# A change to a kernel

A Trainium2 kernel in Tile for eight cores. Each change is traced through the code before it is run; then its result is given, and at the end why.

## The inputs

From the reference program:

~~~python
kernel_name = 'mk_prb_d1_jaxref_r8_a4b6ab'
~~~

The reference program's inputs, by name, type and shape, before any split over the cores:

~~~text
L0_attn_hidden_states: bfloat16 [4, 256, 256]
L0_attn_w_qkv: bfloat16 [256, 8192]
L0_attn_w_z: bfloat16 [256, 4096]
L0_attn_w_b: bfloat16 [256, 32]
L0_attn_w_a: bfloat16 [256, 32]
L0_attn_w_out: bfloat16 [4096, 256]
L0_attn_conv_w: bfloat16 [8192, 4]
L0_attn_dt_bias: bfloat16 [32]
L0_attn_A_log: bfloat16 [32]
L0_attn_norm_weight: bfloat16 [128]
L0_ffn_router_w: bfloat16 [256, 8]
L0_ffn_w1: bfloat16 [8, 256, 1024]
L0_ffn_w2: bfloat16 [8, 512, 256]
L0_ffn_w_gate: bfloat16 [256, 1024]
L0_ffn_w_up: bfloat16 [256, 1024]
L0_ffn_w_down: bfloat16 [1024, 256]
~~~

## The kernel

This version passes the check below.

~~~python
import numpy as np
import ml_dtypes
import concourse.bass as bass
import concourse.tile as tile
from concourse import mybir
from concourse.kernels.custom_comms import mesh
A = mybir.AluOpType
AF = mybir.ActivationFunctionType
BF = mybir.dt.bfloat16
F32 = mybir.dt.float32
CORES = ("core_a", "core_b", "hbm")
def input_shard_spec():
    return {
        "L0_attn_w_z": (None, CORES),
        "L0_attn_w_b": (None, CORES),
        "L0_attn_w_a": (None, CORES),
        "L0_attn_w_out": (CORES, None),
        "L0_attn_dt_bias": (CORES,),
        "L0_attn_A_log": (CORES,),
        "L0_ffn_w1": (CORES, None, None),
        "L0_ffn_w2": (CORES, None, None),
        "L0_ffn_w_gate": (None, CORES),
        "L0_ffn_w_up": (None, CORES),
        "L0_ffn_w_down": (CORES, None),
    }
def bc(ap, axis, n):
    shape = list(ap.shape)
    shape[axis] = n
    return ap.broadcast_to(shape)
def _consts():
    p = np.arange(128)[:, None]
    f = np.arange(128)[None, :]
    ident = (p == f).astype(np.float32)
    sl = (p > f).astype(np.float32)
    u = (p <= f).astype(np.float32)
    neg = np.where(f < p, -30000.0, 0.0)
    nstr = np.where(f > p, -1.0, 0.0)
    c = np.arange(64)[None, :]
    q = p % 64
    ic = (q == c).astype(np.float32)
    bdn = np.where((c > q) & (c // 32 == q // 32), -1.0, 0.0)
    return np.concatenate([ident, sl, u, np.tile(neg, (1, 4)), nstr, ic, bdn], axis=1).astype(ml_dtypes.bfloat16)
def kernel(tc: tile.TileContext, ins: dict, outs: list) -> None:
    nc = tc.nc
    V, S, P, T = nc.vector, nc.scalar, nc.gpsimd, nc.tensor
    out = outs[0]
    g = lambda n: ins["L0_" + n]
    x_in = g("attn_hidden_states")
    groups = [list(range(8))]
    cdram = nc.inline_tensor(_consts(), name="cmasks")
    low_np = (np.arange(8)[None, :] < np.arange(8)[:, None]).astype(ml_dtypes.bfloat16)
    lowdram = nc.inline_tensor(np.ascontiguousarray(low_np), name="lowmask")
    with tc.sbuf_pool(name="sb", bufs=1) as sb, tc.sbuf_pool(name="wk", bufs=2) as wk, \
            tc.psum_pool(name="pa", bufs=2) as pap, tc.psum_pool(name="pg", bufs=4) as pgp, \
            tc.psum_pool(name="pf", bufs=2) as pfp:
        def pa(dtype=F32):
            return pap.tile([128, 512 if dtype == F32 else 1024], dtype, name="pa", tag="pa")
        def pg(dtype=F32):
            return pgp.tile([128, 512 if dtype == F32 else 1024], dtype, name="pg", tag="pg")
        def pf(dtype=F32):
            return pfp.tile([128, 512 if dtype == F32 else 1024], dtype, name="pf", tag="pf")
        turn = [0]
        def evx():
            turn[0] += 1
            return "AADAD"[turn[0] % 5] == "A"
        def evac(e, out, in_):
            (S.copy if e else V.tensor_copy)(out=out, in_=in_)
        act_groups = [[]]
        def grouped(**kw):
            ins_ = S.activation(**kw).ins
            if len(act_groups) > 1:
                for e in act_groups[-2]:
                    tc.add_manual_dep(ins_, e.name, mybir.DependencyInfo(mybir.DependencyClass.NoSync, mybir.DependencyReason.DATA), reason="table order")
            act_groups[-1].append(ins_)
        def expln(**kw):
            grouped(**kw)
        def silu(out, in_):
            grouped(out=out, in_=in_, func=AF.Silu)
        last_wave = [None]
        def mmw(*a, **kw):
            last_wave[0] = T.matmul(*a, **kw).ins
        def evacn(e, out, in_):
            if e:
                S.activation(out=out, in_=in_, func=AF.Copy, scale=-1.0)
            else:
                V.tensor_scalar(out=out, in0=in_, scalar1=-1.0, scalar2=None, op0=A.mult)
        kt = lambda ap: ap.rearrange("(k p) c -> p k c", p=128)
        xs = sb.tile([128, 8, 256], BF, name="xs", tag="xs")
        xv = x_in[:, :, :].rearrange("b (h p) d -> p (b h) d", p=128)
        nc.sync.dma_start(out=xs[:, 0:4, :], in_=xv[:, 0:4, :])
        nc.scalar.dma_start(out=xs[:, 4:8, :], in_=xv[:, 4:8, :])
        cm = sb.tile([128, 3 * 128 + 512 + 256], BF, name="cm")
        nc.scalar.dma_start(out=cm[:], in_=cdram[:, :])
        ident, SL, U = cm[:, 0:128], cm[:, 128:256], cm[:, 256:384]
        NEG4, NSTR, IC, BDN = cm[:, 384:896], cm[:, 896:1024], cm[:, 1024:1088], cm[:, 1088:1152]
        wsm = sb.tile([128, 2, 17], BF, name="wsm")
        dtA = sb.tile([128, 2, 4], BF, name="dtA")
        P.dma_start(out=dtA[:, 0, :], in_=bc(g("attn_dt_bias")[:].rearrange("(o c) -> o c", o=1), 0, 128))
        P.dma_start(out=dtA[:, 1, :], in_=bc(g("attn_A_log")[:].rearrange("(o c) -> o c", o=1), 0, 128))
        nc.sync.dma_start(out=wsm[:, :, 9:13], in_=kt(g("attn_w_a")[:, :]))
        nc.sync.dma_start(out=wsm[:, :, 13:17], in_=kt(g("attn_w_b")[:, :]))
        pid = nc.sync.partition_id()
        wqkv, cwd = g("attn_w_qkv"), g("attn_conv_w")
        wqk = sb.tile([128, 2, 2, 256], BF, name="wqk")
        wv_ = sb.tile([128, 2, 512], BF, name="wv_")
        cw = sb.tile([128, 8, 4], BF, name="cw")
        for q in range(2):
            nc.sync.dma_start(out=wqk[:, :, q, :], in_=kt(wqkv[:, bass.ds(pid * 256 + 2048 * q, 256)]))
        for q in range(2):
            nc.sync.dma_start(out=cw[:, 2 * q:2 * q + 2, :], in_=cwd[bass.ds(pid * 256 + 2048 * q, 256), :].rearrange("(t p) j -> p t j", p=128))
        nc.sync.dma_start(out=wsm[:, :, 0:8], in_=kt(g("ffn_router_w")[:, :]))
        nc.sync.dma_start(out=wsm[:, :, 8:9], in_=kt(g("ffn_router_w")[:, bass.ds(pid, 1)]))
        lowm = sb.tile([128, 8], BF, name="lowm")
        nc.sync.dma_start(out=lowm[:], in_=bc(lowdram[bass.ds(pid, 1), :], 0, 128))
        nc.sync.dma_start(out=wv_[:], in_=kt(wqkv[:, bass.ds(pid * 512 + 4096, 512)]))
        nc.sync.dma_start(out=cw[:, 4:8, :], in_=cwd[bass.ds(pid * 512 + 4096, 512), :].rearrange("(t p) j -> p t j", p=128))
        wz = sb.tile([128, 2, 512], BF, name="wz")
        nc.sync.dma_start(out=wz[:], in_=kt(g("attn_w_z")[:, :]))
        w1 = sb.tile([128, 2, 1024], BF, name="w1")
        nc.sync.dma_start(out=w1[:], in_=g("ffn_w1")[0, :, :].rearrange("(k p) c -> p k c", p=128))
        wga, wup = sb.tile([128, 2, 128], BF, name="wga"), sb.tile([128, 2, 128], BF, name="wup")
        nc.sync.dma_start(out=wga[:], in_=kt(g("ffn_w_gate")[:, :]))
        nc.sync.dma_start(out=wup[:], in_=kt(g("ffn_w_up")[:, :]))
        w2 = sb.tile([128, 4, 256], BF, name="w2")
        nc.sync.dma_start(out=w2[:], in_=g("ffn_w2")[0, :, :].rearrange("(k p) c -> p k c", p=128))
        wdn = sb.tile([128, 256], BF, name="wdn")
        nc.sync.dma_start(out=wdn[:], in_=g("ffn_w_down")[:, :])
        wo = sb.tile([128, 4, 256], BF, name="wo")
        nc.sync.dma_start(out=wo[:], in_=kt(g("attn_w_out")[:, :]))
        nw = sb.tile([128, 1], BF, name="nw")
        nc.sync.dma_start(out=nw[:], in_=g("attn_norm_weight")[:].rearrange("(p o) -> p o", o=1))
        xo = sb.tile([128, 2, 128], BF, name="xo")
        nc.sync.dma_start(out=xo[:], in_=x_in[:, :, :].rearrange("(b e) s d -> b s e d", e=2)[bass.ds(pid // 4, 1), bass.ds(((pid // 2) % 2) * 128, 128), :, bass.ds((pid % 2) * 128, 128)].rearrange("b p e d -> (b p) e d"))
        S.preload_act_table_set("natural_log_exp_and_others")
        ones = sb.tile([128, 128], BF, name="ones")
        V.memset(ones[:], 1.0)
        mhalf = sb.tile([128, 16], F32, name="mhalf")
        V.memset(mhalf[:], -0.5)
        phalf = sb.tile([128, 16], F32, name="phalf")
        V.memset(phalf[:], 0.5)
        mx = sb.tile([128, 8, 4, 260], BF, name="mx")
        V.memset(mx[:, :, :, 0:4], 0.0)
        TTF = [sb.tile([128, 4, 4, 128], BF, name=f"TTF{c}") for c in range(2)]
        warm = pa()
        for _ in range(12):
            T.matmul(warm[:].rearrange("p (h i) -> p h i", h=4), lhsT=ones[:], rhs=bc(ones[:].unsqueeze(1), 1, 4), start=True, stop=True)
        st = sb.tile([128, 8, 6], F32, name="st")
        mv = sb.tile([128, 8, 2], F32, name="mv")
        rstd = sb.tile([128, 8], F32, name="rstd")
        nmr = sb.tile([128, 8], F32, name="nmr")
        epsc = sb.tile([128, 1], F32, name="epsc")
        V.memset(epsc[:], 1e-5)
        xn = sb.tile([128, 8, 256], BF, name="xn", tag="xn")
        xrT = sb.tile([128, 2, 1024], BF, name="xrT", tag="xrT")
        xnT = sb.tile([128, 2, 1024], BF, name="xnT")
        for hf in range(2):
            for k in range(2):
                pt = pg(BF)
                for t in range(4):
                    T.transpose(pt[:, t * 128:(t + 1) * 128], xs[:, hf * 4 + t, k * 128:(k + 1) * 128], ident)
                S.copy(out=xrT[:, k, hf * 512:(hf + 1) * 512], in_=pt[:, 0:512])
        for hf in range(2):
            hs = slice(4 * hf, 4 * hf + 4)
            for t in range(4 * hf, 4 * hf + 4):
                V.bn_stats(out=st[:, t, :], in_=xs[:, t, :])
                V.bn_aggr(out=mv[:, t, :], in_=st[:, t, :])
            expln(out=rstd[:, hs], in_=mv[:, hs, 1], func=AF.Ln, bias=epsc[:])
            expln(out=rstd[:, hs], in_=rstd[:, hs], func=AF.Exp, scale=-0.5)
            V.scalar_tensor_tensor(out=nmr[:, hs], in0=mv[:, hs, 0], scalar=-1.0, in1=rstd[:, hs], op0=A.mult, op1=A.mult)
            for t in range(4 * hf, 4 * hf + 4):
                V.tensor_scalar(out=xn[:, t, :], in0=xs[:, t, :], scalar1=rstd[:, t:t + 1], scalar2=nmr[:, t:t + 1], op0=A.mult, op1=A.add)
            for k in range(2):
                pt = pg(BF)
                for t in range(4):
                    T.transpose(pt[:, t * 128:(t + 1) * 128], xn[:, hf * 4 + t, k * 128:(k + 1) * 128], ident)
                evac(k, xnT[:, k, hf * 512:(hf + 1) * 512], pt[:, 0:512])
        ps = pa()
        for t in range(8):
            for k in range(2):
                T.matmul(ps[:, t * 17:(t + 1) * 17], lhsT=xrT[:, k, t * 128:(t + 1) * 128], rhs=wsm[:, k, :], start=(k == 0), stop=(k == 1))
        cs_ps = pa()
        for k in range(2):
            T.matmul(cs_ps[:, 0:17], lhsT=ones[:], rhs=wsm[:, k, :], start=(k == 0), stop=(k == 1))
        cs = sb.tile([128, 17], F32, name="cs")
        V.tensor_copy(out=cs[:], in_=cs_ps[:, 0:17])
        pj = sb.tile([128, 8, 17], F32, name="pj")
        pj2 = sb.tile([128, 8, 17], F32, name="pj2")
        b8 = lambda ap, n: bc(ap.unsqueeze(2), 2, n)
        V.tensor_tensor(out=pj[:], in0=ps[:, 0:136].rearrange("p (t c) -> p t c", c=17), in1=b8(rstd[:], 17), op=A.mult)
        V.tensor_tensor(out=pj2[:], in0=b8(nmr[:], 17), in1=bc(cs[:].unsqueeze(1), 1, 8), op=A.mult)
        V.tensor_tensor(out=pj[:], in0=pj[:], in1=pj2[:], op=A.add)
        def proj(ct, mk=pf, flip=0):
            w = lambda k: wqk[:, k, ct // 2, (ct % 2) * 128:(ct % 2) * 128 + 128] if ct < 4 else wv_[:, k, (ct - 4) * 128:(ct - 3) * 128]
            for hf in range(2):
                pp = mk()
                for k in range(2):
                    T.matmul(pp[:], lhsT=w(k), rhs=xnT[:, k, hf * 512:(hf + 1) * 512], start=(k == 0), stop=(k == 1))
                evac((hf + flip) % 2, mx[:, ct, 2 * hf:2 * hf + 2, 4:260], pp[:].rearrange("p (b t) -> p b t", b=2))
        for c in range(2):
            P.memset(TTF[c][64:128, :, :, 0:64], 0.0)
        dg = sb.tile([128, 8, 4, 64], BF, name="dg", tag="dg")
        for c in range(8):
            P.tensor_tensor(out=dg[:, c, :, :], in0=bc(IC.unsqueeze(1), 1, 4), in1=bc(cw[:, c, :].unsqueeze(2), 2, 64), op=A.mult)
        for ct in (0, 2, 1, 3):
            proj(ct)
        ab = sb.tile([128, 2, 8, 4], F32, name="ab")
        aa = sb.tile([128, 8, 4], F32, name="aa")
        gg = sb.tile([128, 8, 4], F32, name="gg")
        g16 = sb.tile([128, 8, 4], BF, name="g16")
        beta = sb.tile([128, 8, 4], F32, name="beta")
        lnb = sb.tile([128, 8, 4], F32, name="lnb")
        eA = sb.tile([128, 4], F32, name="eA")
        h8 = lambda ap: bc(ap.unsqueeze(1), 1, 8)
        expln(out=eA[:], in_=dtA[:, 1, :], func=AF.Exp)
        V.tensor_tensor(out=aa[:], in0=pj[:, :, 9:13], in1=h8(dtA[:, 0, :]), op=A.add)
        V.scalar_tensor_tensor(out=ab[:, 0], in0=aa[:], scalar=-1.0, in1=aa[:], op0=A.mult, op1=A.max)
        V.tensor_scalar(out=ab[:, 1], in0=pj[:, :, 13:17], scalar1=-80.0, scalar2=None, op0=A.max)
        expln(out=ab[:], in_=ab[:], func=AF.Exp, scale=-1.0)
        V.tensor_scalar(out=beta[:], in0=ab[:, 1], scalar1=1.0, scalar2=None, op0=A.add)
        expln(out=ab[:], in_=ab[:], func=AF.Ln, bias=1.0)
        V.scalar_tensor_tensor(out=gg[:], in0=aa[:], scalar=0.0, in1=ab[:, 0], op0=A.max, op1=A.add)
        V.scalar_tensor_tensor(out=gg[:], in0=gg[:], scalar=-1.0, in1=h8(eA[:]), op0=A.mult, op1=A.mult)
        V.tensor_scalar(out=lnb[:], in0=ab[:, 1], scalar1=-1.0, scalar2=None, op0=A.mult)
        V.tensor_copy(out=g16[:], in_=gg[:])
        V.reciprocal(out=beta[:], in_=beta[:])
        E = sb.tile([128, 8, 4, 128], BF, name="E")
        NA = sb.tile([128, 8, 4, 128], BF, name="NA")
        E21 = sb.tile([128, 4, 2, 4, 128], BF, name="E21")
        LO, HI = slice(0, 64), slice(64, 128)
        hv2 = (LO, HI)
        GB = sb.tile([128, 2, 4, 2, 64], BF, name="GB")
        gUc = [sb.tile([128, 4, 4, 128], BF, name="gU0", tag="xs"), sb.tile([128, 4, 4, 128], BF, name="gU1", tag="xn")]
        gU = lambda t: gUc[t % 2][:, t // 2]
        def decay(t):
            sg = pa()
            T.matmul(sg[:], lhsT=ident, rhs=NEG4, start=True, stop=False)
            T.matmul(sg[:], lhsT=SL, rhs=gU(t).rearrange("p h i -> p (h i)"), start=False, stop=True)
            expln(out=E[:, t], in_=sg[:].rearrange("p (h i) -> p h i", h=4), func=AF.Exp)
        def bscale(t):
            for h in range(4):
                V.tensor_scalar(out=E[:, t, h, :], in0=E[:, t, h, :], scalar1=beta[:, t, h:h + 1], scalar2=None, op0=A.mult)
        def decay21(b):
            sg = pa()
            T.matmul(sg[:].rearrange("p (h i) -> p h i", h=4), lhsT=SL, rhs=bc(g16[:, 2 * b, :].unsqueeze(2), 2, 128), start=True, stop=False)
            T.matmul(sg[:], lhsT=ones[:], rhs=gU(2 * b + 1).rearrange("p h i -> p (h i)"), start=False, stop=True)
            expln(out=E21[:, b, 0], in_=sg[:].rearrange("p (h i) -> p h i", h=4), func=AF.Exp)
        xnR = sb.tile([128, 2, 1024], BF, name="xnR")
        def route():
            rt1 = sb.tile([128, 8, 8], F32, name="rt1")
            rt2 = sb.tile([128, 8, 8], F32, name="rt2")
            own = bc(pj[:, :, 8:9], 2, 8)
            V.tensor_tensor(out=rt1[:], in0=pj[:, :, 0:8], in1=own, op=A.is_equal)
            V.tensor_tensor(out=rt1[:], in0=rt1[:], in1=h8(lowm[:]), op=A.mult)
            V.tensor_tensor(out=rt2[:], in0=pj[:, :, 0:8], in1=own, op=A.is_gt)
            V.tensor_tensor(out=rt1[:], in0=rt1[:], in1=rt2[:], op=A.add)
            rank = sb.tile([128, 8], F32, name="rank")
            V.tensor_reduce(out=rank[:], in_=rt1[:], axis=mybir.AxisListType.X, op=A.add)
            den = sb.tile([128, 8], F32, name="den")
            V.tensor_scalar(out=den[:], in0=d2[:, :, 0], scalar1=1.0, scalar2=None, op0=A.add)
            V.reciprocal(out=den[:], in_=den[:])
            V.scalar_tensor_tensor(out=rank[:], in0=rank[:], scalar=1.5, in1=d2[:, :, 1], op0=A.is_lt, op1=A.mult)
            V.tensor_tensor(out=rw[:], in0=rank[:], in1=den[:], op=A.mult)
            rwb = sb.tile([128, 1024], BF, name="rwb")
            for hf in range(2):
                pw = pf()
                for t in range(4):
                    T.matmul(pw[:, t * 128:(t + 1) * 128], lhsT=bc(rw[:, 4 * hf + t:4 * hf + t + 1], 1, 128), rhs=ident, start=True, stop=True)
                S.copy(out=rwb[:, hf * 512:(hf + 1) * 512], in_=pw[:])
                for k in range(2):
                    P.tensor_tensor(out=xnR[:, k, hf * 512:(hf + 1) * 512], in0=xnT[:, k, hf * 512:(hf + 1) * 512], in1=rwb[:, hf * 512:(hf + 1) * 512], op=A.mult)
        rw = sb.tile([128, 8], BF, name="rw")
        m8 = sb.tile([128, 8, 8], F32, name="m8")
        for t in range(8):
            V.max(out=m8[:, t, :], in_=pj[:, t, 0:8])
        d2 = sb.tile([128, 8, 2], F32, name="d2")
        V.tensor_tensor(out=d2[:, :, 0], in0=m8[:, :, 1], in1=m8[:, :, 0], op=A.subtract)
        V.tensor_tensor(out=d2[:, :, 1], in0=pj[:, :, 8], in1=m8[:, :, 0], op=A.subtract)
        expln(out=d2[:], in_=d2[:], func=AF.Exp)
        route()
        act_groups.append([])
        KQ = sb.tile([128, 2, 2, 2, 512], BF, name="KQ", tag="KQ")
        sq = sb.tile([128, 2, 2, 2, 512], BF, name="sq", tag="sq")
        def conv_kq(kh, kq):
                ct = (1 - kq) * 2 + kh
                pc = [pg(), pg()]
                for j in range(4):
                    for a in range(2):
                        for th in range(2):
                            T.matmul(pc[a][hv2[th], :].rearrange("p (b t) -> p b t", b=2), lhsT=dg[hv2[a], ct, j, :], rhs=mx[hv2[a], ct, 2 * th:2 * th + 2, 1 + j:257 + j], start=(j == 0), stop=(j == 3), tile_position=(64 * a, 64 * th))
                for a in range(2):
                    silu(out=KQ[:, kh, kq, a, :], in_=pc[a][:])
                V.tensor_tensor(out=sq[:, kh, kq], in0=KQ[:, kh, kq], in1=KQ[:, kh, kq], op=A.mult)
        with tc.high_priority(offset=120):
            for kh in range(2):
                for kq in range(2):
                    conv_kq(kh, kq)
        pss = [pg(), pg()]
        for kh in range(2):
            for kq in range(2):
                for bl in range(2):
                    for c in range(2):
                        col = ((bl * 2 + c) * 2 + kh) * 2 + kq
                        o = bl * 256 + c * 128
                        for a in range(2):
                            for th in range(2):
                                T.matmul(pss[th][:, col:col + 1], lhsT=sq[hv2[th], kh, kq, a, o:o + 128], rhs=ones[hv2[th], 0:1], start=(a == 0), stop=(a == 1), tile_position=(64 * th, 0))
        ssq = sb.tile([128, 4, 2, 2, 2], F32, name="ssq")
        for th in range(2):
            V.tensor_scalar(out=ssq[:, 2 * th:2 * th + 2].rearrange("p b c k q -> p (b c k q)"), in0=pss[th][:, 0:16], scalar1=1e-6, scalar2=None, op0=A.add)
        rk2 = sb.tile([128, 4, 2, 2], F32, name="rk2")
        V.reciprocal(out=rk2[:], in_=ssq[:, :, :, :, 0])
        rki = sb.tile([128, 4, 2, 2], F32, name="rki")
        rqc = sb.tile([128, 4, 2, 2], F32, name="rqc")
        for t in (1, 5, 3, 7):
            P.tensor_tensor(out=gU(t), in0=bc(U.unsqueeze(1), 1, 4), in1=bc(g16[:, t, :].unsqueeze(2), 2, 128), op=A.mult)
        act_groups.append([])
        for t in (0, 4, 2, 6):
            for h in range(4):
                V.tensor_scalar(out=gU(t)[:, h, :], in0=U, scalar1=gg[:, t, h:h + 1], scalar2=None, op0=A.mult)
            decay(t)
        for t in (0, 4, 2, 6):
            bscale(t)
        for t in (1, 5, 3, 7):
            decay(t)
            decay21(t // 2)
        for t in (1, 5, 3, 7):
            bscale(t)
        act_groups.append([])
        G1 = sb.tile([128, 4, 2, 2, 256], BF, name="G1")
        G2 = sb.tile([128, 4, 2, 2, 128], BF, name="G2")
        XTA = [sb.tile([128, 4, 2, 2, 64], BF, name=f"XTA{c}") for c in range(2)]
        def gscale(e, out, in_, sc):
            if e:
                S.activation(out=out, in_=in_, func=AF.Copy, scale=sc)
            else:
                V.tensor_scalar(out=out, in0=in_, scalar1=sc, scalar2=None, op0=A.mult)
        def gram(bl, c):
            n = 256 if c == 0 else 128
            G = G1 if c == 0 else G2
            o = bl * 256 + c * 128
            for kh in range(2):
                pp = [pg(), pg()]
                pv = [p_[:, 0:2 * n].rearrange("p (q t) -> p q t", q=2) for p_ in pp]
                for a in range(2):
                    for th in range(2):
                        T.matmul(pv[th], lhsT=KQ[hv2[th], kh, 0, a, o:o + 128], rhs=KQ[hv2[th], kh, :, a, o:o + n], start=(a == 0), stop=(a == 1), tile_position=(64 * th, 0))
                for th in range(2):
                    b = 2 * th + bl
                    gscale((kh + th) % 2, G[:, b, kh], pv[th], rk2[:, b, c, kh:kh + 1])
            for hv in hv2:
                for b in (bl, bl + 2):
                    V.tensor_tensor(out=GB[hv, c, b], in0=G[hv, b, :, 0, hv], in1=bc(BDN[hv, :].unsqueeze(1), 1, 2), op=A.mult)
            for b in (bl, bl + 2):
                for hv in hv2:
                    V.tensor_tensor(out=XTA[c][hv, b], in0=bc(GB[hv, c, b].unsqueeze(2), 2, 2), in1=E[hv, 2 * b + c, :, hv].rearrange("p (s m) j -> p s m j", s=2), op=A.mult)
        km = lambda ap: ap.rearrange("p (k m) i -> p k m i", k=2)
        def np_(t, q, e):
            b, c = t // 2, t % 2
            src = G1[:, b, :, q, 0:128] if c == 0 else G2[:, b, :, q, :]
            e.tensor_tensor(out=km((E if q else NA)[:, t]), in0=bc(src.unsqueeze(2), 2, 2), in1=km(E[:, t]), op=A.mult)
        def np21(b):
            for h in range(4):
                V.tensor_scalar(out=E21[:, b, 0, h, :], in0=E21[:, b, 0, h, :], scalar1=beta[:, 2 * b, h:h + 1], scalar2=None, op0=A.mult)
            for q in (1, 0):
                P.tensor_tensor(out=km(E21[:, b, q]), in0=bc(G1[:, b, :, q:q + 1, 128:256], 2, 2), in1=km(E21[:, b, 0]), op=A.mult)
        vv = sb.tile([128, 8, 4, 128], BF, name="vv")
        vs = vv
        zs = sb.tile([128, 8, 512], BF, name="zs")
        act = sb.tile([128, 5, 1024], BF, name="act")
        def vconv(b):
            pc = [pf(), pf()]
            for c in range(2):
                for h in range(4):
                    o = (c * 4 + h) * 64
                    for j in range(4):
                        for a in range(2):
                            T.matmul(pc[a][:, o:o + 64], lhsT=mx[hv2[a], 4 + h, b, c * 128 + 1 + j:c * 128 + 129 + j], rhs=dg[hv2[a], 4 + h, j, :], start=(j == 0), stop=(j == 3), tile_position=(64 * a, 0))
            for a in range(2):
                silu(out=vv[:, 2 * b:2 * b + 2, :, 64 * a:64 * a + 64], in_=pc[a][:].rearrange("p (c h x) -> p c h x", c=2, h=4))
            for t in (2 * b, 2 * b + 1):
                for kh in range(2):
                    V.tensor_scalar(out=vs[:, t, 2 * kh:2 * kh + 2, :], in0=vv[:, t, 2 * kh:2 * kh + 2, :], scalar1=rki[:, t // 2, t % 2, kh:kh + 1], scalar2=None, op0=A.mult)
        def zproj(t):
            pz = pa()
            for k in range(2):
                T.matmul(pz[:], lhsT=xnT[:, k, t * 128:(t + 1) * 128], rhs=wz[:, k, :], start=(k == 0), stop=(k == 1))
            silu(out=zs[:, t, :], in_=pz[:])
        def glu(i, hf, mk, mk2):
            tk = slice(hf * 512, hf * 512 + 512)
            pgt = mk()
            for k in range(2):
                lw = w1[:, k, i * 128:(i + 1) * 128] if i < 4 else wga[:, k, :]
                m_ = T.matmul(pgt[:], lhsT=lw, rhs=xnT[:, k, tk], start=(k == 0), stop=(k == 1)).ins
                if k == 0 and last_wave[0] is not None:
                    tc.add_manual_dep(m_, last_wave[0].name, mybir.DependencyInfo(mybir.DependencyClass.NoSync, mybir.DependencyReason.DATA), reason="fill behind a wave stage")
            sgl = wk.tile([128, 512], BF, name="sgl", tag="sgl")
            silu(out=sgl[:], in_=pgt[:])
            pu = mk2()
            for k in range(2):
                lw = w1[:, k, 512 + i * 128:512 + (i + 1) * 128] if i < 4 else wup[:, k, :]
                T.matmul(pu[:], lhsT=lw, rhs=(xnR if i < 4 else xnT)[:, k, tk], start=(k == 0), stop=(k == 1))
            V.tensor_tensor(out=act[:, i, tk], in0=pu[:], in1=sgl[:], op=A.mult)
        wos = sb.tile([128, 4, 256], BF, name="wos")
        nwf = sb.tile([128, 1], F32, name="nwf")
        def prep():
            V.tensor_scalar(out=rqc[:], in0=ssq[:, :, :, :, 1], scalar1=1.28e-4, scalar2=None, op0=A.mult)
            V.tensor_copy(out=nwf[:], in_=nw[:])
            V.tensor_scalar(out=wos[:], in0=wo[:], scalar1=nwf[:, 0:1], scalar2=None, op0=A.mult)
        def lv0(c, p, st_):
            B0 = st_["B0"]
            for r in range(2):
                ps_ = pg()
                pv = ps_[:].rearrange("p (b m x) -> p b m x", b=2, m=2)
                for bi in range(2):
                    b = p + 2 * bi
                    for i in range(2):
                        tp = (64 * r, 64 * i)
                        mmw(pv[hv2[i], bi, :, 0:64], lhsT=IC[hv2[r], :], rhs=XTA[c][hv2[r], b, i, :, :], start=True, stop=True, tile_position=tp)
                        for m in range(2):
                            mmw(pv[hv2[i], bi, m, 64:128], lhsT=XTA[c][hv2[r], b, i, m, :], rhs=IC[hv2[r], :], start=True, stop=True, tile_position=tp)
                evac(evx(), B0[:, p::2, r], pv)
        def lv1(c, b, st_):
            B0, A1 = st_["B0"], st_["A1"]
            for r in range(2):
                ps_ = pg()
                pv = ps_[:, 0:384].rearrange("p (m x) -> p m x", m=2)
                for i in range(2):
                    tp = (64 * r, 64 * i)
                    mmw(pv[hv2[i], :, 64:128], lhsT=IC[hv2[r], :], rhs=B0[hv2[r], b, i, :, 0:64], start=True, stop=True, tile_position=tp, skip_group_check=True)
                    mmw(pv[hv2[i], :, 64:128], lhsT=IC[hv2[r], :], rhs=bc(IC[hv2[r], :].unsqueeze(1), 1, 2), start=False, stop=True, tile_position=tp, skip_group_check=True)
                    for m in range(2):
                        Xb, XTb = B0[hv2[r], b, i, m, 64:128], B0[hv2[r], b, i, m, 0:64]
                        mmw(pv[hv2[i], m, 0:64], lhsT=Xb, rhs=XTb, start=True, stop=True, tile_position=tp, skip_group_check=True)
                        mmw(pv[hv2[i], m, 128:192], lhsT=XTb, rhs=Xb, start=True, stop=True, tile_position=tp, skip_group_check=True)
                evac(evx(), A1[:, b, r], pv)
        def lvg(c, b, src, dst):
            for r in range(2):
                ps_ = pg()
                pv = ps_[:, 0:384].rearrange("p (m x) -> p m x", m=2)
                for i in range(2):
                    tp = (64 * r, 64 * i)
                    for m in range(2):
                        s_ = src[hv2[r], b, i, m, :]
                        mmw(pv[hv2[i], m, 0:128], lhsT=s_[:, 128:192], rhs=s_[:, 0:128], start=True, stop=True, tile_position=tp, skip_group_check=True)
                        mmw(pv[hv2[i], m, 128:192], lhsT=s_[:, 0:64], rhs=s_[:, 128:192], start=True, stop=True, tile_position=tp, skip_group_check=True)
                    mmw(pv[hv2[i], :, 64:128], lhsT=IC[hv2[r], :], rhs=src[hv2[r], b, i, :, 64:128], start=False, stop=True, tile_position=tp, skip_group_check=True)
                evac(evx(), dst[:, b, r], pv)
        def lv4(c, p, st_):
            A3, B4 = st_["A3"], st_["B4"]
            for r in range(2):
                ps_ = pg()
                pv = ps_[:].rearrange("p (b m x) -> p b m x", b=2, m=2)
                for bi in range(2):
                    b = p + 2 * bi
                    for i in range(2):
                        tp = (64 * r, 64 * i)
                        for m in range(2):
                            s_ = A3[hv2[r], b, i, m, :]
                            mmw(pv[hv2[i], bi, m, 0:64], lhsT=s_[:, 128:192], rhs=s_[:, 64:128], start=True, stop=True, tile_position=tp, skip_group_check=True)
                            mmw(pv[hv2[i], bi, m, 64:128], lhsT=s_[:, 0:64], rhs=s_[:, 128:192], start=True, stop=True, tile_position=tp, skip_group_check=True)
                        mmw(pv[hv2[i], bi, :, 0:64], lhsT=IC[hv2[r], :], rhs=A3[hv2[r], b, i, :, 64:128], start=False, stop=True, tile_position=tp, skip_group_check=True)
                        mmw(pv[hv2[i], bi, :, 64:128], lhsT=IC[hv2[r], :], rhs=bc(IC[hv2[r], :].unsqueeze(1), 1, 2), start=False, stop=True, tile_position=tp, skip_group_check=True)
                evac(evx(), B4[:, p::2, r], pv)
        def lv5(c, p, st_):
            B4, TS = st_["B4"], st_["TS"]
            for r in range(2):
                ps_ = pg()
                pv = ps_[:].rearrange("p (b m x) -> p b m x", b=2, m=2)
                for bi in range(2):
                    b = p + 2 * bi
                    for i in range(2):
                        tp = (64 * r, 64 * i)
                        for m in range(2):
                            tt, xi = B4[hv2[r], b, i, m, 0:64], B4[hv2[r], b, i, m, 64:128]
                            mmw(pv[hv2[i], bi, m, 0:64], lhsT=xi, rhs=tt, start=True, stop=True, tile_position=tp)
                            mmw(pv[hv2[i], bi, m, 64:128], lhsT=tt, rhs=xi, start=True, stop=True, tile_position=tp)
                bs, hs = slice(p, 4, 2), slice(2 * r, 2 * r + 2)
                e_ = evx()
                evac(e_, TS[:, bs, hs, :], pv[:, :, :, 64:128])
                evac(e_, TTF[c][LO, bs, hs, 0:64], pv[LO, :, :, 0:64])
                evac(e_, TTF[c][HI, bs, hs, 64:128], pv[HI, :, :, 0:64])
        def mrg1(c, p, st_):
            TS, W = st_["TS"], st_["W"]
            bs = slice(p, 4, 2)
            for a in range(2):
                r0, r1 = slice(64 * a, 64 * a + 32), slice(64 * a + 32, 64 * a + 64)
                ps_ = pg()
                pv = ps_[:, 0:256].rearrange("p (b h x) -> p b h x", b=2, h=4)
                for bi in range(2):
                    for h in range(4):
                        b = p + 2 * bi
                        mmw(pv[r1, bi, h, :], lhsT=NA[r0, 2 * b + c, h, r1], rhs=TS[r0, b, h, 0:32], start=True, stop=True, tile_position=(64 * a, 64 * a + 32))
                evacn(a, W[r1, bs], pv[r1])
        def mrg2(c, p, st_):
            TS, W = st_["TS"], st_["W"]
            bs = slice(p, 4, 2)
            for a in range(2):
                r0, r1 = slice(64 * a, 64 * a + 32), slice(64 * a + 32, 64 * a + 64)
                ps_ = pg()
                pv = ps_[:, 0:256].rearrange("p (b h x) -> p b h x", b=2, h=4)
                if a == 0:
                    ps3 = pg()
                    pv3 = ps3[:, 0:256].rearrange("p (b h x) -> p b h x", b=2, h=4)
                for bi in range(2):
                    for h in range(4):
                        b = p + 2 * bi
                        if a == 0:
                            mmw(pv3[r1, bi, h, :], lhsT=TTF[c][r1, b, h, r1], rhs=W[r1, b, h, :], start=True, stop=True, tile_position=(32, 32))
                        mmw(pv[r0, bi, h, :], lhsT=W[r1, b, h, :], rhs=TTF[c][r1, b, h, r1], start=True, stop=True, tile_position=(64 * a + 32, 64 * a))
                if a == 0:
                    evac(1, TS[r1, bs, :, 0:32], pv3[r1])
                evac(0, TTF[c][r0, bs, :, r1], pv[r0])
        def mrg3(c, p, st_):
            TS, W6 = st_["TS"], st_["W6"]
            ps_ = pg()
            pv = ps_[:].rearrange("p (b h x) -> p b h x", b=2, h=4)
            for bi in range(2):
                for h in range(4):
                    b = p + 2 * bi
                    mmw(pv[HI, bi, h, :], lhsT=NA[LO, 2 * b + c, h, HI], rhs=TS[LO, b, h, :], start=True, stop=True, tile_position=(0, 64))
            evacn(p, W6[HI, p::2], pv[HI])
        def mrg4(c, p, st_):
            W6 = st_["W6"]
            ps_ = pg()
            pv = ps_[:].rearrange("p (b h x) -> p b h x", b=2, h=4)
            for bi in range(2):
                for h in range(4):
                    b = p + 2 * bi
                    mmw(pv[LO, bi, h, :], lhsT=W6[HI, b, h, :], rhs=TTF[c][HI, b, h, HI], start=True, stop=True, tile_position=(64, 0))
            evac(1 - p, TTF[c][LO, p::2, :, HI], pv[LO])
        def wave_tiles(c):
            mk = lambda n, sh: sb.tile([128, 4] + sh, BF, name=f"{n}_{c}", tag="sq" if n == "A1" else n)
            return {"B0": mk("B0", [2, 2, 128]), "A1": mk("A1", [2, 2, 192]), "B2": mk("B2", [2, 2, 192]), "A3": mk("A3", [2, 2, 192]),
                    "B4": mk("B4", [2, 2, 128]), "TS": mk(f"TS{c}", [4, 64]), "W": mk("W", [4, 32]), "W6": mk("W6", [4, 64])}
        def each(f, c, *a):
            return lambda: [f(c, b, *a) for b in ((0, 2, 1, 3) if f in (lv1, lvg) else (0, 1))]
        def stages(c, st_):
            return [each(lv0, c, st_), each(lv1, c, st_), each(lvg, c, st_["A1"], st_["B2"]), each(lvg, c, st_["B2"], st_["A3"])] + \
                [each(f, c, st_) for f in (lv4, lv5, mrg1, mrg2, mrg3, mrg4)]
        part = sb.tile([128, 2, 4, 256], BF, name="part", tag="xrT")
        Y = sb.tile([128, 8, 4, 128], BF, name="Y", tag="KQ")
        R1 = sb.tile([128, 4, 4, 128], BF, name="R1")
        po_, rr_, og_ = {}, {}, {}
        def ysolve(t, mk):
            b, c = t // 2, t % 2
            py = mk()
            rhs = vs[:, t] if c == 0 else R1[:, b]
            for h in range(4):
                T.matmul(py[:, h * 128:(h + 1) * 128], lhsT=TTF[c][:, b, h, :], rhs=rhs[:, h, :], start=True, stop=True)
            evac(b % 2, Y[:, t].rearrange("p h c -> p (h c)"), py[:])
        def cross(b, mk):
            px = mk()
            for h in range(4):
                T.matmul(px[:, h * 128:(h + 1) * 128], lhsT=E21[:, b, 0, h, :], rhs=Y[:, 2 * b, h, :], start=True, stop=True)
            V.tensor_tensor(out=R1[:, b].rearrange("p h c -> p (h c)"), in0=vs[:, 2 * b + 1].rearrange("p h c -> p (h c)"), in1=px[:], op=A.subtract)
        def ocalc(t, mk):
            b, c = t // 2, t % 2
            po = mk()
            po_[t] = po
            for h in range(4):
                hs = slice(h * 128, (h + 1) * 128)
                T.matmul(po[:, hs], lhsT=E[:, t, h, :], rhs=Y[:, t, h, :], start=True, stop=(c == 0))
                if c == 1:
                    T.matmul(po[:, hs], lhsT=E21[:, b, 1, h, :], rhs=Y[:, 2 * b, h, :], start=False, stop=True)
            ss = wk.tile([128, 4], F32, name="ss", tag="ss", bufs=4)
            junk = wk.tile([128, 128], BF, name="junk", tag="junk")
            for h in range(4):
                S.activation(out=junk[:], in_=po[:, h * 128:(h + 1) * 128], func=AF.Square, accum_out=ss[:, h:h + 1])
            rr = wk.tile([128, 2, 2], F32, name="rr", tag="rr", bufs=4)
            V.scalar_tensor_tensor(out=rr[:], in0=ss[:].rearrange("p (k h) -> p k h", k=2), scalar=1.0 / 128, in1=bc(rqc[:, b, c, :].unsqueeze(2), 2, 2), op0=A.mult, op1=A.add)
            r = wk.tile([128, 4], F32, name="r", tag="r", bufs=4)
            P.tensor_tensor(out=r[:], in0=rr[:].rearrange("p k h -> p (k h)"), in1=mhalf[:, 0:4], op=A.pow)
            rr_[t] = r
        def ogate(t):
            og = zs[:, t, :]
            for h in range(4):
                hs = slice(h * 128, (h + 1) * 128)
                V.scalar_tensor_tensor(out=og[:, hs], in0=po_[t][:, hs], scalar=rr_[t][:, h:h + 1], in1=zs[:, t, hs], op0=A.mult, op1=A.mult)
            og_[t] = og
        def oproj(t, mk, mk2):
            pt = mk(BF)
            for h in range(4):
                T.transpose(pt[:, h * 128:(h + 1) * 128], og_[t][:, h * 128:(h + 1) * 128], ident)
            oT = wk.tile([128, 512], BF, name="oT", tag="oT", bufs=2)
            S.copy(out=oT[:], in_=pt[:, 0:512])
            tk = slice(t * 128, (t + 1) * 128)
            pr = mk2()
            for i in range(5):
                T.matmul(pr[:, 0:256], lhsT=act[:, i, tk], rhs=w2[:, i, :] if i < 4 else wdn[:], start=(i == 0), stop=False)
            for h in range(4):
                T.matmul(pr[:, 0:256], lhsT=oT[:, h * 128:(h + 1) * 128], rhs=wos[:, h, :], start=False, stop=(h == 3))
            evac(t % 2, part[:, t // 2 % 2, t // 4 * 2 + t % 2, :], pr[:, 0:256])
        def exchange(e):
            parts = sb.tile([128, 8, 128], BF, name=f"parts{e}")
            every = sb.tile([128, 8, 128], BF, name=f"every{e}")
            fin = sb.tile([128, 128], BF, name=f"fin{e}")
            mesh.tile_mesh_alltoall_device(tc, parts[:], part[:, e].rearrange("p t (s c) -> p (t s) c", s=2), "R p S c -> S p R c", replica_groups=groups)
            pq = pa()
            T.matmul(pq[:, 0:128], lhsT=ident, rhs=xo[:, e, :], start=True, stop=False)
            for r in range(8):
                T.matmul(pq[:, 0:128], lhsT=ident, rhs=parts[:, r, :], start=False, stop=(r == 7))
            V.tensor_copy(out=fin[:], in_=pq[:, 0:128])
            mesh.tile_mesh_allgather_device(tc, every[:], fin[:], "R p c -> S p R c", replica_groups=groups)
            for b2 in range(2):
                (nc.scalar if e and b2 else nc.sync).dma_start(out=out[2 * b2 + e, :, :].rearrange("(c p) d -> p c d", p=128), in_=every[:, 4 * b2:4 * b2 + 4].rearrange("p (c s) x -> p c (s x)", s=2))
        for h in range(2):
            proj(4 + h, pf, h)
        for c in range(2):
            for bl in range(2):
                gram(bl, c)
        for h in range(2, 4):
            proj(4 + h, pf, h)
        for t in (0, 1, 4, 5, 2, 3, 6, 7):
            zproj(t)
        sg0 = stages(0, wave_tiles(0))
        sg1 = stages(1, wave_tiles(1))
        for t in (0, 4, 2, 6, 1, 5, 3, 7):
            np_(t, 0, P)
        P.tensor_tensor(out=rki[:], in0=ssq[:, :, :, :, 0], in1=phalf[:].rearrange("p (b c k) -> p b c k", b=4, c=2), op=A.pow)
        units = [(i, hf) for i in (4, 0, 1, 2, 3) for hf in range(2)]
        for i in range(len(sg0) + 1):
            if i < len(sg0):
                sg0[i]()
            if i:
                sg1[i - 1]()
            for _ in range((0, 1, 1, 1, 1, 1, 1, 1, 1, 1, 1)[i]):
                glu(*units.pop(0), pf, pa)
        prep()
        for t in (0, 4, 2, 6, 1, 5, 3, 7):
            np_(t, 1, V)
        def solve(b):
            ysolve(2 * b, pg)
            np21(b)
            cross(b, pg)
            ysolve(2 * b + 1, pg)
            for t in (2 * b, 2 * b + 1):
                ocalc(t, pg)
                ogate(t)
        for b in (0, 2, 1, 3):
            vconv(b)
        for b in (0, 2, 1, 3):
            solve(b)
        for e in range(2):
            for t in (2 * e, 2 * e + 1, 2 * e + 4, 2 * e + 5):
                oproj(t, pa, pf)
            exchange(e)
~~~

## The check

Each version is built for the chip and then run in the instruction-level simulator with its race detector on. The run must end, and the outputs must be finite and agree with the reference within bounds. A version can fail by a data race, a semaphore race, a deadlock, NaN or inf, wrong values, a read of memory that it has not written, or a refusal by the build. The simulator fills memory that was never written with NaN and refuses most reads of bytes that still belong to an earlier tile. Tile gives a tile its slot at its first write; tiles of one tag take their slots in the order in which the code first writes them, while other ready work may be reordered; a deadlock over slots is found when the kernel is built. The race detector takes semaphore waits and drains, with what follows from them, as order. Queue order serves between TensorE's matmuls and transposes, except in the row-tile case below; on another engine it does not order a compute instruction's write after an earlier compute instruction's read, whatever the distance. It also counts as data races, when nothing orders them, two engines on one PSUM bank and 32-partition quadrant, reads included; two matmuls from different row tiles of one tiling mode into one bank and quadrant; and two Pool instructions in which different Q7 cores both read or both write the same 16 partitions, the cores being counted from each operand's start partition. A wait on an engine's compute instruction covers its earlier compute instructions. Most reads of SBUF or PSUM bytes last written under another tensor's name are refused, padding included.

## Change 1, to the kernel above

~~~diff
--- before.py
+++ after.py
@@ -33,13 +33,11 @@
     ident = (p == f).astype(np.float32)
     sl = (p > f).astype(np.float32)
     u = (p <= f).astype(np.float32)
-    neg = np.where(f < p, -30000.0, 0.0)
-    nstr = np.where(f > p, -1.0, 0.0)
     c = np.arange(64)[None, :]
     q = p % 64
     ic = (q == c).astype(np.float32)
     bdn = np.where((c > q) & (c // 32 == q // 32), -1.0, 0.0)
-    return np.concatenate([ident, sl, u, np.tile(neg, (1, 4)), nstr, ic, bdn], axis=1).astype(ml_dtypes.bfloat16)
+    return np.concatenate([ident, sl, u, ic, bdn], axis=1).astype(ml_dtypes.bfloat16)
 def kernel(tc: tile.TileContext, ins: dict, outs: list) -> None:
     nc = tc.nc
     V, S, P, T = nc.vector, nc.scalar, nc.gpsimd, nc.tensor
@@ -77,6 +75,10 @@
         def silu(out, in_):
             grouped(out=out, in_=in_, func=AF.Silu)
         last_wave = [None]
+        bank = [0]
+        def pw6():
+            bank[0] += 1
+            return (pa if bank[0] % 3 == 0 else pg)()
         def mmw(*a, **kw):
             last_wave[0] = T.matmul(*a, **kw).ins
         def evacn(e, out, in_):
@@ -89,10 +91,10 @@
         xv = x_in[:, :, :].rearrange("b (h p) d -> p (b h) d", p=128)
         nc.sync.dma_start(out=xs[:, 0:4, :], in_=xv[:, 0:4, :])
         nc.scalar.dma_start(out=xs[:, 4:8, :], in_=xv[:, 4:8, :])
-        cm = sb.tile([128, 3 * 128 + 512 + 256], BF, name="cm")
+        cm = sb.tile([128, 512], BF, name="cm")
         nc.scalar.dma_start(out=cm[:], in_=cdram[:, :])
         ident, SL, U = cm[:, 0:128], cm[:, 128:256], cm[:, 256:384]
-        NEG4, NSTR, IC, BDN = cm[:, 384:896], cm[:, 896:1024], cm[:, 1024:1088], cm[:, 1088:1152]
+        IC, BDN = cm[:, 384:448], cm[:, 448:512]
         wsm = sb.tile([128, 2, 17], BF, name="wsm")
         dtA = sb.tile([128, 2, 4], BF, name="dtA")
         P.dma_start(out=dtA[:, 0, :], in_=bc(g("attn_dt_bias")[:].rearrange("(o c) -> o c", o=1), 0, 128))
@@ -207,8 +209,7 @@
         aa = sb.tile([128, 8, 4], F32, name="aa")
         gg = sb.tile([128, 8, 4], F32, name="gg")
         g16 = sb.tile([128, 8, 4], BF, name="g16")
-        beta = sb.tile([128, 8, 4], F32, name="beta")
-        lnb = sb.tile([128, 8, 4], F32, name="lnb")
+        lnb = sb.tile([128, 8, 4], BF, name="lnb")
         eA = sb.tile([128, 4], F32, name="eA")
         h8 = lambda ap: bc(ap.unsqueeze(1), 1, 8)
         expln(out=eA[:], in_=dtA[:, 1, :], func=AF.Exp)
@@ -216,13 +217,11 @@
         V.scalar_tensor_tensor(out=ab[:, 0], in0=aa[:], scalar=-1.0, in1=aa[:], op0=A.mult, op1=A.max)
         V.tensor_scalar(out=ab[:, 1], in0=pj[:, :, 13:17], scalar1=-80.0, scalar2=None, op0=A.max)
         expln(out=ab[:], in_=ab[:], func=AF.Exp, scale=-1.0)
-        V.tensor_scalar(out=beta[:], in0=ab[:, 1], scalar1=1.0, scalar2=None, op0=A.add)
         expln(out=ab[:], in_=ab[:], func=AF.Ln, bias=1.0)
         V.scalar_tensor_tensor(out=gg[:], in0=aa[:], scalar=0.0, in1=ab[:, 0], op0=A.max, op1=A.add)
         V.scalar_tensor_tensor(out=gg[:], in0=gg[:], scalar=-1.0, in1=h8(eA[:]), op0=A.mult, op1=A.mult)
         V.tensor_scalar(out=lnb[:], in0=ab[:, 1], scalar1=-1.0, scalar2=None, op0=A.mult)
         V.tensor_copy(out=g16[:], in_=gg[:])
-        V.reciprocal(out=beta[:], in_=beta[:])
         E = sb.tile([128, 8, 4, 128], BF, name="E")
         NA = sb.tile([128, 8, 4, 128], BF, name="NA")
         E21 = sb.tile([128, 4, 2, 4, 128], BF, name="E21")
@@ -233,15 +232,13 @@
         gU = lambda t: gUc[t % 2][:, t // 2]
         def decay(t):
             sg = pa()
-            T.matmul(sg[:], lhsT=ident, rhs=NEG4, start=True, stop=False)
+            T.matmul(sg[:].rearrange("p (h i) -> p h i", h=4), lhsT=ident, rhs=bc(lnb[:, t, :].unsqueeze(2), 2, 128), start=True, stop=False)
             T.matmul(sg[:], lhsT=SL, rhs=gU(t).rearrange("p h i -> p (h i)"), start=False, stop=True)
             expln(out=E[:, t], in_=sg[:].rearrange("p (h i) -> p h i", h=4), func=AF.Exp)
-        def bscale(t):
-            for h in range(4):
-                V.tensor_scalar(out=E[:, t, h, :], in0=E[:, t, h, :], scalar1=beta[:, t, h:h + 1], scalar2=None, op0=A.mult)
         def decay21(b):
             sg = pa()
             T.matmul(sg[:].rearrange("p (h i) -> p h i", h=4), lhsT=SL, rhs=bc(g16[:, 2 * b, :].unsqueeze(2), 2, 128), start=True, stop=False)
+            T.matmul(sg[:].rearrange("p (h i) -> p h i", h=4), lhsT=ident, rhs=bc(lnb[:, 2 * b, :].unsqueeze(2), 2, 128), start=False, stop=False)
             T.matmul(sg[:], lhsT=ones[:], rhs=gU(2 * b + 1).rearrange("p h i -> p (h i)"), start=False, stop=True)
             expln(out=E21[:, b, 0], in_=sg[:].rearrange("p (h i) -> p h i", h=4), func=AF.Exp)
         xnR = sb.tile([128, 2, 1024], BF, name="xnR")
@@ -318,13 +315,9 @@
             for h in range(4):
                 V.tensor_scalar(out=gU(t)[:, h, :], in0=U, scalar1=gg[:, t, h:h + 1], scalar2=None, op0=A.mult)
             decay(t)
-        for t in (0, 4, 2, 6):
-            bscale(t)
         for t in (1, 5, 3, 7):
             decay(t)
             decay21(t // 2)
-        for t in (1, 5, 3, 7):
-            bscale(t)
         act_groups.append([])
         G1 = sb.tile([128, 4, 2, 2, 256], BF, name="G1")
         G2 = sb.tile([128, 4, 2, 2, 128], BF, name="G2")
@@ -357,10 +350,10 @@
         def np_(t, q, e):
             b, c = t // 2, t % 2
             src = G1[:, b, :, q, 0:128] if c == 0 else G2[:, b, :, q, :]
+            if q:
+                e.tensor_tensor(out=src, in0=src, in1=bc(U.unsqueeze(1), 1, 2), op=A.mult)
             e.tensor_tensor(out=km((E if q else NA)[:, t]), in0=bc(src.unsqueeze(2), 2, 2), in1=km(E[:, t]), op=A.mult)
         def np21(b):
-            for h in range(4):
-                V.tensor_scalar(out=E21[:, b, 0, h, :], in0=E21[:, b, 0, h, :], scalar1=beta[:, 2 * b, h:h + 1], scalar2=None, op0=A.mult)
             for q in (1, 0):
                 P.tensor_tensor(out=km(E21[:, b, q]), in0=bc(G1[:, b, :, q:q + 1, 128:256], 2, 2), in1=km(E21[:, b, 0]), op=A.mult)
         vv = sb.tile([128, 8, 4, 128], BF, name="vv")
@@ -409,7 +402,7 @@
         def lv0(c, p, st_):
             B0 = st_["B0"]
             for r in range(2):
-                ps_ = pg()
+                ps_ = pw6()
                 pv = ps_[:].rearrange("p (b m x) -> p b m x", b=2, m=2)
                 for bi in range(2):
                     b = p + 2 * bi
@@ -422,7 +415,7 @@
         def lv1(c, b, st_):
             B0, A1 = st_["B0"], st_["A1"]
             for r in range(2):
-                ps_ = pg()
+                ps_ = pw6()
                 pv = ps_[:, 0:384].rearrange("p (m x) -> p m x", m=2)
                 for i in range(2):
                     tp = (64 * r, 64 * i)
@@ -435,7 +428,7 @@
                 evac(evx(), A1[:, b, r], pv)
         def lvg(c, b, src, dst):
             for r in range(2):
-                ps_ = pg()
+                ps_ = pw6()
                 pv = ps_[:, 0:384].rearrange("p (m x) -> p m x", m=2)
                 for i in range(2):
                     tp = (64 * r, 64 * i)
@@ -448,7 +441,7 @@
         def lv4(c, p, st_):
             A3, B4 = st_["A3"], st_["B4"]
             for r in range(2):
-                ps_ = pg()
+                ps_ = pw6()
                 pv = ps_[:].rearrange("p (b m x) -> p b m x", b=2, m=2)
                 for bi in range(2):
                     b = p + 2 * bi
@@ -464,7 +457,7 @@
         def lv5(c, p, st_):
             B4, TS = st_["B4"], st_["TS"]
             for r in range(2):
-                ps_ = pg()
+                ps_ = pw6()
                 pv = ps_[:].rearrange("p (b m x) -> p b m x", b=2, m=2)
                 for bi in range(2):
                     b = p + 2 * bi
@@ -484,7 +477,7 @@
             bs = slice(p, 4, 2)
             for a in range(2):
                 r0, r1 = slice(64 * a, 64 * a + 32), slice(64 * a + 32, 64 * a + 64)
-                ps_ = pg()
+                ps_ = pw6()
                 pv = ps_[:, 0:256].rearrange("p (b h x) -> p b h x", b=2, h=4)
                 for bi in range(2):
                     for h in range(4):
@@ -496,10 +489,10 @@
             bs = slice(p, 4, 2)
             for a in range(2):
                 r0, r1 = slice(64 * a, 64 * a + 32), slice(64 * a + 32, 64 * a + 64)
-                ps_ = pg()
+                ps_ = pw6()
                 pv = ps_[:, 0:256].rearrange("p (b h x) -> p b h x", b=2, h=4)
                 if a == 0:
-                    ps3 = pg()
+                    ps3 = pw6()
                     pv3 = ps3[:, 0:256].rearrange("p (b h x) -> p b h x", b=2, h=4)
                 for bi in range(2):
                     for h in range(4):
@@ -512,7 +505,7 @@
                 evac(0, TTF[c][r0, bs, :, r1], pv[r0])
         def mrg3(c, p, st_):
             TS, W6 = st_["TS"], st_["W6"]
-            ps_ = pg()
+            ps_ = pw6()
             pv = ps_[:].rearrange("p (b h x) -> p b h x", b=2, h=4)
             for bi in range(2):
                 for h in range(4):
@@ -521,7 +514,7 @@
             evacn(p, W6[HI, p::2], pv[HI])
         def mrg4(c, p, st_):
             W6 = st_["W6"]
-            ps_ = pg()
+            ps_ = pw6()
             pv = ps_[:].rearrange("p (b h x) -> p b h x", b=2, h=4)
             for bi in range(2):
                 for h in range(4):
@@ -605,9 +598,8 @@
                 (nc.scalar if e and b2 else nc.sync).dma_start(out=out[2 * b2 + e, :, :].rearrange("(c p) d -> p c d", p=128), in_=every[:, 4 * b2:4 * b2 + 4].rearrange("p (c s) x -> p c (s x)", s=2))
         for h in range(2):
             proj(4 + h, pf, h)
-        for c in range(2):
-            for bl in range(2):
-                gram(bl, c)
+        for bl in range(2):
+            gram(bl, 0)
         for h in range(2, 4):
             proj(4 + h, pf, h)
         for t in (0, 1, 4, 5, 2, 3, 6, 7):
@@ -617,17 +609,22 @@
         for t in (0, 4, 2, 6, 1, 5, 3, 7):
             np_(t, 0, P)
         P.tensor_tensor(out=rki[:], in0=ssq[:, :, :, :, 0], in1=phalf[:].rearrange("p (b c k) -> p b c k", b=4, c=2), op=A.pow)
-        units = [(i, hf) for i in (4, 0, 1, 2, 3) for hf in range(2)]
+        g_ = lambda i, hf: lambda: glu(i, hf, pf, pf)
+        v_ = lambda b: lambda: vconv(b)
+        fill = [[], [g_(4, 0)], [g_(4, 1)], [g_(0, 0)], [g_(0, 1)], [g_(1, 0)], [g_(1, 1), v_(0)], [g_(2, 0), v_(2)], [g_(2, 1), v_(1)], [g_(3, 0)], [v_(3), g_(3, 1)]]
         for i in range(len(sg0) + 1):
             if i < len(sg0):
                 sg0[i]()
-            if i:
+            if i == 0:
+                for bl in range(2):
+                    gram(bl, 1)
+            else:
                 sg1[i - 1]()
-            for _ in range((0, 1, 1, 1, 1, 1, 1, 1, 1, 1, 1)[i]):
-                glu(*units.pop(0), pf, pa)
+            for f in fill[i]:
+                f()
         prep()
         for t in (0, 4, 2, 6, 1, 5, 3, 7):
-            np_(t, 1, V)
+            np_(t, 1, P)
         def solve(b):
             ysolve(2 * b, pg)
             np21(b)
@@ -637,8 +634,6 @@
                 ocalc(t, pg)
                 ogate(t)
         for b in (0, 2, 1, 3):
-            vconv(b)
-        for b in (0, 2, 1, 3):
             solve(b)
         for e in range(2):
             for t in (2 * e, 2 * e + 1, 2 * e + 4, 2 * e + 5):
~~~

### Trace

1. The diff, in order.
 - `_consts`: drops `neg` and `nstr`; the DRAM constant is narrower.
 - `bank`, `pw6()`: every third call returns a `pa` tile, otherwise `pg`.
 - `cm`: 512 columns; `IC` and `BDN` move to 384 and 448.
 - `beta` goes; `lnb` becomes BF16.
 - `decay`: the first matmul now has rhs `lnb` instead of `NEG4`; `decay21` gains a middle matmul with `lnb`; `bscale` and its two loops go.
 - `np_`: for q=1, multiplies `src` by `U` in place; `np21` loses its beta scaling.
 - The wave functions take `pw6()` (tags `pa`, `pg`).
 - `gram(bl, 1)` moves from before the projections to trip i=0 of the wave loop.
 - `fill` replaces `units`: `glu` uses `pf, pf`, and `vconv` moves into the wave loop.
 - `np_(t, 1, ...)` moves from V to P.

2. Constants. Is the width consistent? ident, sl and u give 384, ic 64, bdn 64, total 512. `cm` is `[128, 512]`, and the slices are 384:448 and 448:512. `NEG4` was read only in `decay`, and `NSTR` nowhere. The concatenation order matches the slices, so this closes.

3. `lnb` as a matmul operand. `V.tensor_scalar(out=lnb[:], in0=ab[:, 1], ...)` writes BF16 before `decay` is traced; ab[:,1] then holds ln(1+exp(-b)), so lnb = ln sigmoid(b). `bc(lnb[:, t, :].unsqueeze(2), 2, 128)` is [128, 4, 128], 512 columns, one bank. With `ident` as stationary operand, output row m gets lnb[m,t,h]. Previously E was multiplied by `beta[:, t, h:h+1]`, also per row. exp(lnb + s) equals beta·exp(s). BF16 rounding of lnb is at most about 0.4% of lnb, so for lnb near -0.7 the factor shifts by about 0.3%, comparable to BF16 storage of E. In `decay21` the flags are start=True, then False, then stop=True; one group in one bank. The Trainium skill's page on PSUM says only the first matmul of a group clears the bits, which is what is written. `beta` has no surviving reader.

4. The removed mask. For i <= m, `SL` and `gU` give the sum over m<k<=i, which is empty, so E there is beta[m], finite, not 0. Who reads those entries?
 - `XTA` multiplies by `GB`, masked by `BDN` (c > q within a 32 block).
 - `mrg1` reads `NA[r0, ..., r1]`, rows 0:32 by columns 32:64 or rows 64:96 by 96:128, all above the diagonal.
 - `mrg3` reads `NA[LO, ..., HI]`, above the diagonal.
 - `ocalc` reads E after `np_(t, 1, P)`, where `src` was multiplied by `U` (p <= f).
 Every consumer is masked or reads above the diagonal. No value fault here.

5. `np_` with q=1 on Pool. `src` for c=0 is G1[:, b, :, 1, 0:128], shape [128, 2, 128]; U broadcast matches it. `np21` reads columns 128:256, untouched by the mask. All operands are SBUF and start at partition 0, so each core stays on its own 16 partitions. The in-place write is elementwise. Legal.

6. `pw6`. Calls 1, 2 give `pg`, call 3 gives `pa`, call 6 `pa`. In `mrg2` with a=0 two tiles are open: at worst one `pa` and one `pg`, or two `pg` of four. Each is evacuated in the same function. `zproj` and the later `oproj` share `pa` but hold nothing across the waves. No cycle over slots appears. The two row halves r go into different tiles `ps_`, so no bank is shared between row tiles by this change.

7. `fill`. `glu(i, hf, pf, pf)`: `pgt` takes one of two `pf` slots and is read by `silu`; `pu` takes the other. `vconv` takes two `pf` tiles, both read by `silu`. Trips: i=0 empty, i=6 `glu` then `vconv(0)`, i=10 `vconv(3)` then `glu(3,1)`. That makes ten glu units and four vconv, the same sets as before. `vconv` reads `rki`, written by `P.tensor_tensor(out=rki[:]...)` ahead of the loop, and mx channels 4 to 7, written by `proj(4 + h)`. Ordered by data dependencies.

8. The moved `gram(bl, 1)`. Who writes G2, and who reads it first? `gram` is the sole writer of the q=0 plane: `G = G1 if c == 0 else G2` and `gscale(..., G[:, b, kh], pv[th], ...)`. After the change the order of the code is: `gram(0, 0)`, `gram(1, 0)`; proj 6, 7; zproj; `sg0`, `sg1` built; then
 `for t in (0, 4, 2, 6, 1, 5, 3, 7): np_(t, 0, P)`; then the wave loop, whose trip i=0 runs `sg0[0]()` and only then `gram(bl, 1)`.
 - t=0: c=0, src = G1[:, 0, :, 0, 0:128], written by `gram(0, 0)`. Good.
 - t=6: b=3, c=0, written by `gram(1, 0)`, b in (1, 3). Good.
 - t=1: b=0, c=1, `src = G2[:, b, :, q, :]`, that is G2[:, 0, :, 0, :]. No line before this one has written G2.
 - t=7: G2[:, 3, :, 0, :], likewise unwritten.

9. Could something still put the write first? Was the `np_(t, 0, P)` loop moved? In the hunk around `sg1` it is an unchanged context line above the loop. Does a dependency force the later write ahead? Tile tracks dependencies in the order in which the code is traced, so a read traced before the write gives a write-after-read edge, which holds the write behind the read. The read thus has no producer. `G2` has its own name in `sb` and no shared tag, so no earlier contents exist under it.

10. Does the same move starve other readers? `sg1[0]` (lv0 with c=1) runs at i=1 and reads `XTA[1]`, written by `gram(bl, 1)` at i=0. Good. `gram(bl, 1)` reads E for odd t before `np_(t, 1, P)` overwrites it, since that stands after the loop. `XTA[0]` comes from `gram(bl, 0)`, before `sg0[0]`. Only the four odd `np_(t, 0, P)` calls are broken.

11. Weighing. The masks, bias folding, banks and fill order hold. Four Pool multiplies read G2 ahead of its only writer, on every schedule. That is met first as a read of a tile never written, whether noticed when the tile has no slot or when the simulator meets unwritten bytes; NaN through `NA` into `mrg1` and `mrg3` would be the later symptom. The forecast is a failure by reading unwritten memory.

Verdict before the run: it reads memory that it has not written, or goes out of bounds (chance of passing: 3 in 100).

### Result

The version read memory that it had not written, or went out of bounds.

~~~text
concourse.bass_interp.WorkerFailure: Worker process crashed during simulation: 1 (exit code 1), 2 (exit code 1), 3 (exit code 1), 4 (exit code 1), 5 (exit code 1), 6 (exit code 1), 7 (exit code 1), 8 (exit code 1)
Worker 1 raised RuntimeError: Attempt to read data for sbuf tensor G2_633 (id: 69) accessed memory that's uninitialized
(The other workers' errors are in this exception's `raised`, and on stderr.)
~~~

## Trying a fix

Step 8 found this fault. The message's tensor G2_633 is the tile `G2`, whose plane 0 the odd calls of `np_(t, 0, P)` read before `gram(bl, 1)` writes it. Those four multiplies have to follow both `gram(bl, 1)` calls and precede `mrg1` with c=1, on trip 7.

~~~diff
--- before.py
+++ after.py
@@ -607,5 +607,5 @@
         sg0 = stages(0, wave_tiles(0))
         sg1 = stages(1, wave_tiles(1))
-        for t in (0, 4, 2, 6, 1, 5, 3, 7):
+        for t in (0, 4, 2, 6):
             np_(t, 0, P)
         P.tensor_tensor(out=rki[:], in0=ssq[:, :, :, :, 0], in1=phalf[:].rearrange("p (b c k) -> p b c k", b=4, c=2), op=A.pow)
@@ -619,4 +619,6 @@
                 for bl in range(2):
                     gram(bl, 1)
+                for t in (1, 5, 3, 7):
+                    np_(t, 0, P)
             else:
                 sg1[i - 1]()
~~~

The four odd multiplies now follow the only writer of `G2`, and still precede the readers of `NA` on trips 7 and 9 and the overwrite of `E` by `np_(t, 1, P)`. No tile is added. The crash may have hidden a fault of rounding in the BF16 `lnb`; none shows in the code, so a pass is likely. Chance of passing: 87 in 100.

The patched version passed the check.

The run confirms that the four odd multiplies were the fault and that the shared slots and BF16 `lnb` pass; the patched version was not run on a chip. The patch cures the fault by giving the reads their data, with no order beyond that. No part of the change is given up. The odd calls could also stand later, up to `mrg1` with c=1 on trip 7. No run tested either hunk alone.

## Why change 1 failed

Tile derives dependencies from the order of the code. In straight code a write traced after a read can at most be held behind that read; it cannot feed it. The `np_` calls therefore need their `gram` call ahead of them in the code. In the kernel before the change, all the `gram(bl, c)` calls ran before the `np_` loop, which protected the same lines.

A chip would be harmed (not run): the odd blocks of `NA`, consumed by `mrg1` and `mrg3` with c=1, would be products with whatever bytes SBUF held. The code settles this.

The trace in hindsight. The forecast was right. Step 8 decided it, by running the `np_` loop by hand against the new place of `gram(bl, 1)`; step 9 rightly closed the escape through dependencies. Step 8's "the sole writer of the q=0 plane" holds, because the new in-place multiply in `np_` writes only the q=1 plane, and the widths of step 2 recount correctly. Step 11 and the try speak of the only writer of `G2` as a whole; that holds for plane 0 alone, since the odd calls of `np_(t, 1, P)` now write plane 1. Step 1 is loose in saying that `gram(bl, 1)` stood "before the projections": `proj` 0 to 5 came ahead of it, and `proj` 6 and 7 and `zproj` after. Step 6's claim "No cycle over slots appears" was argued briefly, and the patched version, which keeps `pw6` and the same fill, supports it; likewise the dropped mask and the folded `lnb` of steps 3 and 4.

To carry over. When a producer call is moved into a later loop, list every reader of the tile it writes, by index, and check that each still stands after it in the code; in straight code, unrolled Python loops included, Tile does not make a read wait for a write traced later.
